# A change to a kernel

A Trainium2 kernel in raw Bass. Each change is traced through the code before it is run; then its result is given, and at the end why.

## The inputs

From the reference program:

~~~python
kernel_name = 'mk_decoder_preln_d1_seqx_r8_8033e1'
~~~

The reference program's inputs, by name, type and shape:

~~~text
x: float32 [8, 256, 128]
ctx_1024: float32 [8, 1601, 128]
fside_BxS2_0: float32 [8, 1601]
L0_attn_WQ_w: float32 [128, 128]
L0_attn_WQ_b: float32 [128]
L0_attn_WK_w: float32 [128, 128]
L0_attn_WK_b: float32 [128]
L0_attn_WV_w: float32 [128, 128]
L0_attn_WV_b: float32 [128]
L0_attn_Wo_w: float32 [128, 128]
L0_attn_Wo_b: float32 [128]
L0_xattn_wq: float32 [128, 128]
L0_xattn_bq: float32 [128]
L0_xattn_wk: float32 [128, 128]
L0_xattn_bk: float32 [128]
L0_xattn_wv: float32 [128, 128]
L0_xattn_bv: float32 [128]
L0_xattn_wo: float32 [128, 128]
L0_xattn_bo: float32 [128]
L0_ffn_gate_w: float32 [8, 128]
L0_ffn_w_gate: float32 [8, 128, 256]
L0_ffn_w_up: float32 [8, 128, 256]
L0_ffn_w_down: float32 [8, 256, 128]
~~~

## The kernel

This version passes the check below. Parts that the changes do not touch are left out, as marked.

~~~python
from contextlib import ExitStack
import numpy as np
import concourse.bass as bass
from concourse import mybir
F32 = mybir.dt.float32
BF16 = mybir.dt.bfloat16
ALU = mybir.AluOpType
ACT = mybir.ActivationFunctionType
AX = mybir.AxisListType
B, T, D, H = 8, 256, 128, 16
DK = D // H
S2 = 1601
E, F = 8, 256
N = B * T
P = 128
NT = N // P
TT = T // P
EPS = 1e-5
SCALE = DK ** -0.5
MASKED = -1e30
G = 4
GJ = 2 * G
# ... lines 23 to 27 left out
VW = DK + 1
K_PART = [1, 2, 1, 2, 1, 3]
Q_PART = [1, 1, 2, 2, 3, 1]
NPROD = len(K_PART)
PROWS = NPROD * DK
MP = 3
KROWS = MP + PROWS
LOG_SHIFT = 20
CK = 512
NC = N // CK
CT = CK // P
def sems(nc, ctx, names):
# ... lines 40 to 46 stand in the diff
            return ctx.enter_context(nc.sbuf_tensor("c_" + name, shape, dt))
        self.wk, self.wv, self.bk, self.bv = sb("wk", [D, D]), sb("wv", [D, D]), sb("bk", [D, 1]), sb("bv", [P, D])
        self.cx = [sb(f"ctx{i}", [D, S2]) for i in range(2)]
# ... lines 50 to 61 stand in the diff
        src = io["ctxT"][:, b * S2:(b + 1) * S2] if isinstance(b, int) else \
            io["ctxT"][:, bass.ds(b * S2, S2)]
# ... lines 64 to 78 stand in the diff
        sp.wait_ge(drained, values_drained)
        sp.dma_start(scr["v"][one].rearrange("o p v -> (o p) v"),
                     self.vb[i][:].rearrange("p g t v -> p (g t v)")).then_inc(self.stored[i], 16)
    def store_log(self, sp, scr):
        sp.wait_ge(self.log_steps, self.LOG_STEPS)
        for j in range(MP):
            for par in range(2):
                sp.dma_start(scr["ks"][:, par, j, :, :],
                             self.lp[j][:].unsqueeze(1).broadcast_to([B, GJ, S2]))\
                  .then_inc(self.stored_log, 16)
    def tensor_keys(self, pe, filled, drained, use, bank, i, half, c):
        if c == 0:
            pe.wait_ge(self.ctx_in[i], half * 16 + 16)
# ... lines 92 to 122 left out
    def scalar_first(self, act, i, half, keys_drained, drained):
        act.wait_ge(drained, keys_drained)
        act.wait_ge(self.stored[i], 16 * self.STORES * (half + 1))
        act.copy(self.kp[i][0][:], self.keys[:]).then_inc(self.first, 1)
    def scalar_second(self, act, i, b):
        act.wait_ge(self.rested, b + 1)
        act.copy(self.kp[i][1][:], self.rest[:]).then_inc(self.second, 1)
    def pool_rest(self, pool, i, b, first):
        pool.wait_ge(self.first, b + 1)
        if not first:
            pool.wait_ge(self.third, b)
        pool.tensor_tensor(self.rest[:], self.keys[:], self.kp[i][0][:], ALU.subtract)\
           .then_inc(self.rested, 1)
    def pool_third(self, pool, i, b):
        pool.wait_ge(self.second, b + 1)
# ... lines 138 to 146 stand in the diff
        for i in range(2):
            pool.memset(self.vb[i][:], 1.0).then_inc(self.ones_set, 1)
        pool.wait_ge(self.log_steps, 1)
        pool.tensor_scalar(self.lw[:], self.lw[:], -LOG_SHIFT * float(np.log(2.0)), None, ALU.add)\
            .then_inc(self.log_steps, 1)
        pool.wait_ge(self.log_steps, 2)
        pool.tensor_copy(self.lp[0][:], self.lw[:]).then_inc(self.log_steps, 1)
        pool.wait_ge(self.log_steps, 3)
        pool.tensor_tensor(self.lrest[:], self.lw[:], self.lp[0][:], ALU.subtract).then_inc(self.log_steps, 1)
        pool.wait_ge(self.log_steps, 4)
        pool.tensor_copy(self.lp[1][:], self.lrest[:]).then_inc(self.log_steps, 1)
        pool.wait_ge(self.log_steps, 5)
        pool.tensor_tensor(self.lrest[:], self.lrest[:], self.lp[1][:], ALU.subtract)\
# ... lines 160 to 165 stand in the diff
        self.mv = ctx.enter_context(nc.sbuf_tensor(tag + "meanvar", [P, NT, 2], F32))
        self.rs = ctx.enter_context(nc.sbuf_tensor(tag + "rstd", [P, NT, 2], F32))
        self.eps = ctx.enter_context(nc.sbuf_tensor(tag + "eps", [P, 1], F32))
        self.stats, self.rooted, self.ready, self.turned, self.out = sems(
            nc, ctx, " ".join(tag + n for n in "stats_s rooted_s ready_s turned_s out_s".split()))
def norm_vector(dve, nm, x, xn):
# ... lines 172 to 180 left out
    for t in range(NT):
        dve.tensor_scalar(xn[:, t, :], x[:, t, :], nm.mv[:, t, 0:1], nm.rs[:, t, 1:2],
                          ALU.subtract, ALU.mult).then_inc(nm.ready, 1)
def norm_scalar_root(act, nm):
    act.wait_ge(nm.stats, 1 + 2 * NT)
    act.activation(nm.rs[:, :, 0], nm.mv[:, :, 1], ACT.Sqrt, bias=nm.eps[:]).then_inc(nm.rooted, 1)
def norm_scalar_out(act, nm, bank2, xnT, c):
    act.wait_ge(nm.turned, c + 1)
    act.copy(xnT[:, c * CK:(c + 1) * CK], bank2[c % 2]).then_inc(nm.out, 1)
def norm_tensor(pe, nm, xn, ident, bank2, c):
    pe.wait_ge(nm.ready, CT * (c + 1))
    if c >= 2:
        pe.wait_ge(nm.out, c - 1)
# ... lines 194 to 223 stand in the diff
                    sp.dma_start(bias[n][:], io["b_" + n]).then_inc(w_in, 16)
# ... lines 225 to 242 stand in the diff
                for c in range(NC):
                    norm_tensor(pe, nm, xn, ident, banks[5:7], c)
                    if c == 0:
                        pe.wait_ge(w_in, 16 * NW)
                    pe.wait_ge(nm.out, c + 1)
                    for i, n in enumerate(names):
                        if c:
                            pe.wait_ge(drained, PC * (c - 1) + i + 1)
                        pe.matmul(banks[i], w[n][:], xnT[:, c * CK:(c + 1) * CK],
                                  start=True, stop=True).then_inc(proj, 1)
                    if c:
                        pe.wait_ge(drained, PC * c)
                    for t in range(CT):
                        mm = pe.matmul(banks[4][:, t * D:(t + 1) * D],
                                       xnT[:, c * CK + t * P:c * CK + (t + 1) * P], wv[:],
                                       start=True, stop=True)
# ... lines 259 to 264 stand in the diff
                    if c + 1 < NC:
                        norm_scalar_out(act, nm, banks[5:7], xnT, c + 1)
                    o = slice(c * CK, (c + 1) * CK)
                    for i in range(2):
                        act.wait_ge(whole, 2 * c + i + 1)
                        act.copy(part[i][0][:, o], turned[i][0][:]).then_inc(first, 1)
                    for i in range(2):
                        act.wait_ge(rest_s, 2 * c + i + 1)
# ... lines 273 to 291 stand in the diff
                    for i in range(2):
                        if c:
                            dve.wait_ge(first, 2 * (c - 1) + i + 1)
                        for s in range(2):
                            n = names[2 * i + s]
                            dve.wait_ge(proj, PC * c + 2 * i + s + 1)
                            dve.scalar_tensor_tensor(
# ... lines 299 to 302 left out
                                op0=ALU.add, op1=ALU.mult).then_inc(drained, 1)
                        dve.wait_ge(drained, PC * c + 2 * i + 2)
                        dve.tensor_tensor(turned[i][0][:], turned[i][0][:], turned[i][1][:], ALU.add)\
                           .then_inc(whole, 1)
# ... lines 307 to 350 left out
def vector_output(dve, filled, drained, use, tiles, bank, x, b):
    n = len(tiles)
    part = x[:, TT * b + tiles[0]:TT * b + tiles[0] + n, :] if isinstance(b, int) else \
# ... lines 354 to 380 left out
def over_pairs(eng, batch):
    batch(0, 0, 0, True, False)
    with eng.Fori(0, B // 2 - 1) as i:
# ... lines 384 to 395 stand in the diff
        wo = sb("wo", [D, D])
        probs = sb("probs", [P, 4, 2, 2 * T])
        nmax, nrest, zero = (sb(n, [P, 2, 2 * GJ]) for n in ("nmax", "nrest", "zero"))
        mparts = sb("mparts", [P, 2, MP, 2 * GJ], BF16)
        mrows = sb("mrows", [4 * MP * GJ, P], BF16)
        ub = [sb(f"u{i}", [P, T]) for i in range(2)]
# ... lines 402 to 409 stand in the diff
        values_in = sems(nc, ctx, "s_values_in0 s_values_in1")
        S = S4.rearrange("p (u c w) -> p u c w", u=2, c=2)
        MC = 2 * GJ * MP
# ... lines 413 to 415 left out
        AFTER = base(B - 1, False) + SRING - SA - 1
        with nc.Block() as block:
# ... lines 418 to 425 stand in the diff
                                 scr["ks_self"][:, :, :, toks].rearrange("c r n t -> (c r) n t"))\
                      .then_inc(load_in[s], 16)
                    for par in range(2):
                        sp.dma_start(qb[s][PROWS * par:PROWS * (par + 1), par, :, :],
                                     scr["qs_self"][par, :, :, toks]).then_inc(load_in[s], 16)
                    vsrc = v_all[:, TT * b:TT * (b + 1)] if isinstance(b, int) else \
                        v_all[:, bass.ds(b * TT, TT)]
                    sp.dma_start(vv[s][:].rearrange("p t h v -> p (t h v)"),
                                 vsrc.rearrange("p t h v -> p (t h v)")).then_inc(values_in[s], 16)
                def maxima_rows(use, s):
                    sp.wait_ge(drained, use + 1)
                    for par in range(2):
# ... lines 438 to 446 stand in the diff
                        load(b + 1, 1 - s)
# ... lines 448 to 453 stand in the diff
                            if kind == "maxima":
                                maxima_rows(n, 1 - s)
# ... lines 456 to 466 stand in the diff
                        pe.wait_ge(drained, use - 2)
                    keys = (qt + 1) * P
                    rows = slice(0, 2 * PROWS)
# ... lines 470 to 477 left out
                def turn_maxima(use, r, nsplit):
                    pe.wait_ge(msplit, nsplit)
# ... lines 480 to 500 left out
                def batch(b, s, half, first, last):
                    n0, rb = b * SU, (SA + 1 if first else SA + 1 + SRING - 3)
                    use, k = base(b, first), 0
                    for u in range(SU):
# ... lines 505 to 524 left out
                        for kind, a in self_ring(u, first, last):
# ... lines 526 to 534 left out
                            elif kind == "context values":
                                context.tensor_values(pe, filled, drained, use + k, ring[r], s, a)
                            elif kind == "sums":
                                if u == 1:
                                    last_sums = use + k
                                tensor_sums(pe, filled, evac, drained, use + k, ring[r], ub[a % 2],
                                            b * G + a + 1 - (G if u == 1 else 0), ident)
                            elif kind == "turn":
                                turned = use + k
                                tensor_turn(pe, filled, drained, use + k, last_sums, a, ring[r], y, ident)
                            else:
                                tensor_output(pe, filled, drained, use + k, turned, a, ring[r],
                                              yT, wo)
                            k += 1
                        if u == 1:
# ... lines 550 to 555 stand in the diff
                            ub[(G - 1) % 2], B * G, ident)
                n = AFTER + 1
                tensor_turn(pe, filled, drained, n, AFTER, range(TT), ring[n % 3], y, ident)
                tensor_output(pe, filled, drained, n + 1, n, range(TT), ring[(n + 1) % 3], yT, wo)
            @block.scalar
            def _(act):
                def evacuate(group, gn, wait):
                    act.wait_ge(valued, gn * 2 + 2)
                    if wait:
                        act.wait_ge(normed, gn - 1)
                    act.copy(ub[group % 2][:], U[:, 0:T]).then_inc(evac, 1)
                def batch(b, s, half, first, last):
                    for u in range(SU):
                        n = b * SU + u
                        act.wait_ge(scored, n + 1)
                        if not (first and u < 4):
                            act.wait_ge(valued, n - 3)
                        w = 2 * (T - (u % 2) * P)
                        act.activation(probs[:, u % 4, :, 0:w], S[:, u % 2, :, 0:w], ACT.Exp)\
                           .then_inc(exped, 1)
                        if u % 2 == 0 and not (first and u == 0):
                            group = u // 2 - 1
                            evacuate(group % G, b * G + group, not (first and u < 6))
                        if u == 2:
# ... lines 580 to 593 stand in the diff
                    pool.wait_ge(msplit, b * 4 + 1)
                    pool.tensor_tensor(nrest[:], nmax[:], mparts[:, :, 0, :], ALU.subtract)\
                        .then_inc(msplit, 1)
                    pool.wait_ge(msplit, b * 4 + 2)
                    pool.tensor_tensor(mparts[:, :, 1, :], nrest[:], zero[:], ALU.add).then_inc(msplit, 1)
                    pool.wait_ge(msplit, b * 4 + 3)
# ... lines 600 to 608 stand in the diff
                    for u in range(SU):
                        for kind, a in self_ring(u, first, last):
                            n = n + 1
                            if kind == "scores" and a == SA - 1:
                                split(b + 1, n)
                    context.pool_third(pool, s, b)
# ... lines 615 to 625 stand in the diff
                    out = nmax[:, par, :].rearrange("p (n q) -> p n q", q=TT)[:, gj:gj + cnt, qt]
                    dve.tensor_reduce(out, ring[r][:].rearrange("p (n k) -> p n k", n=cnt), AX.X,
                                      ALU.max, negate=True).then_inc(drained, 1)
                def maxima_out(use, r, s, half, wait):
                    dve.wait_ge(filled, use + 1)
                    if wait:
                        dve.wait_ge(m_in[s], (half + 1) * 32)
# ... lines 633 to 637 left out
                def batch(b, s, half, first, last):
                    use, rb, k = base(b, first), (SA + 1 if first else SA + 1 + SRING - 3), 0
                    for u in range(SU):
                        for kind, a in self_ring(u, first, last):
# ... lines 642 to 646 left out
                            elif kind == "context keys":
                                context.vector_keys(dve, filled, drained, use + k, ring[r], a, b, first)
                            elif kind == "context values":
                                context.vector_values(dve, filled, drained, use + k, ring[r], s, half, a)
                            elif kind == "sums":
                                vector_sums(dve, filled, normed, drained, use + k,
                                            b * G + a - (G if u == 1 else 0), a, ring[r], rec[a % 2], y)
                            elif kind == "turn":
                                vector_turn(dve, filled, drained, use + k, a, ring[r], yT)
# ... lines 656 to 669 stand in the diff
        w, bias, sbias, bo = sb("w", [D, D]), sb("b", [D, 1]), sb("sb", [D, 1]), sb("bo", [P, D])
        whole = sb("whole", [D, N])
# ... lines 672 to 693 stand in the diff
                    norm_tensor(pe, nm, xn, ident, banks[5:7], c)
                    if c == 0:
                        pe.wait_ge(w_in, 48)
                    pe.wait_ge(nm.out, c + 1)
                    pe.matmul(banks[c], w[:], xnT[:, c * CK:(c + 1) * CK],
                              start=True, stop=True).then_inc(proj, 1)
            @block.scalar
            def _(act):
                norm_scalar_root(act, nm)
                norm_scalar_out(act, nm, banks[5:7], xnT, 0)
                for c in range(NC):
# ... lines 705 to 707 left out
                    act.wait_ge(whole_s, c + 1)
# ... lines 709 to 749 left out
def cross_uses(first, last):
    return sum(len(cross_ring(g, kt, first, last)) for g in range(G) for kt in range(KT))
def over_batches(eng, batch):
    batch(0, True, False)
# ... lines 754 to 765 stand in the diff
        pmax = sb("pmax", [P, 2, 2 * TT, CH])
        nmax, nrest, zero = (sb(n, [P, 2, 2 * TT]) for n in ("nmax", "nrest", "zero"))
        mparts = sb("mparts", [P, 2, MP, 2 * TT], BF16)
# ... lines 769 to 773 left out
        (w_in, set_up, filled, drained, maxed, scored, exped, valued, evac, normed, msplit) = sems(
            nc, ctx, "x_w_in x_set_up x_ring_filled x_ring_drained x_maxed x_scored x_exped x_valued "
                     "x_evac x_normed x_msplit")
        m_in = sems(nc, ctx, "x_max_in0 x_max_in1 x_max_in2 x_max_in3")
        load_in = sems(nc, ctx, "x_load_in0 x_load_in1 x_load_in2 x_load_in3")
        S = S4.rearrange("p (u c w) -> p u c w", u=2, c=2)
        MC = 2 * TT * MP
# ... lines 781 to 787 stand in the diff
            return PRO if first else (b - 1) * UM + PRO + U0
        def start_bank(first):
            return PRO if first else PRO + U0
        AFTER = PRO + U0 + (B - 2) * UM + UL
# ... lines 792 to 804 stand in the diff
                def load(b, g):
                    one = slice(b, b + 1) if isinstance(b, int) else bass.ds(b, 1)
                    toks = slice(b * T, (b + 1) * T) if isinstance(b, int) else bass.ds(b * T, T)
                    sp.dma_start(kb[g][0:2 * KROWS, :, :],
                                 scr["ks"][one, :, :, 2 * g:2 * g + 2, :]
                                 .rearrange("o c r j k -> (o c r) j k")).then_inc(load_in[g], 16)
                    for par in range(2):
                        sp.dma_start(qb[g][KROWS * par + MP:KROWS * (par + 1), par, :, :],
                                     scr["qs"][par, :, 2 * g:2 * g + 2, toks])\
                          .then_inc(load_in[g], 16)
                    sp.dma_start(vv[g][:].rearrange("p t h v -> p (t h v)"),
                                 scr["v"][one, :, g * KT * 4 * VW:(g + 1) * KT * 4 * VW]
                                 .rearrange("o p v -> (o p) v")).then_inc(load_in[g], 16)
                def maxima_rows(use, g):
                    sp.wait_ge(drained, use + 1)
                    for par in range(2):
# ... lines 821 to 831 stand in the diff
                        if not (first and g == 0) and not (last and g > 0):
                            sp.wait_ge(valued, b * UNITS + g * KT)
# ... lines 834 to 837 left out
                                    maxima_rows(n, (g + 1) % G)
                                n = n + 1
# ... lines 840 to 847 stand in the diff
                        pe.wait_ge(drained, use - 2)
                    rows = slice(0, 2 * KROWS)
# ... lines 850 to 852 left out
                def turn_maxima(use, r, groups):
                    pe.wait_ge(msplit, groups * 4)
# ... lines 855 to 858 left out
                def values(n, g, kt, groups):
                    pe.wait_ge(exped, n + 1)
                    if kt == 0 and groups is not None:
                        pe.wait_ge(evac, groups)
# ... lines 863 to 877 left out
                def batch(b, first, last):
                    use, k = base(b, first), 0
                    for g in range(G):
                        pe.wait_ge(m_in[g], (b + 1) * 32)
                        for kt in range(KT):
# ... lines 883 to 891 left out
                            for kind, a in cross_ring(g, kt, first, last):
# ... lines 893 to 900 left out
                                elif kind == "sums":
                                    last_sums = use + k
                                    tensor_sums(pe, filled, evac, drained, use + k, ring[r],
# ... lines 904 to 912 left out
                            if u > 0:
                                pg, pk = divmod(u - 1, KT)
# ... lines 915 to 920 stand in the diff
                            ub[(G - 1) % 2], NG, ident)
                n = AFTER + 1
                tensor_turn(pe, filled, drained, n, AFTER, range(TT), ring[n % 3], y, ident)
                tensor_output(pe, filled, drained, n + 1, n, range(TT), ring[(n + 1) % 3], yT, wo)
            @block.scalar
            def _(act):
                def evacuate(g, units, groups):
                    act.wait_ge(valued, units)
                    if groups is not None:
                        act.wait_ge(normed, groups)
                    act.copy(ub[g % 2][:], U[:, 0:T]).then_inc(evac, 1)
                def batch(b, first, last):
                    for u in range(UNITS):
                        g, kt = divmod(u, KT)
                        m = P if kt < KT - 1 else LAST
                        act.wait_ge(scored, b * UNITS + u + 1)
                        if not (first and u < 4):
                            act.wait_ge(valued, b * UNITS + u - 3)
                        act.activation(probs[0:m, u % 4, :, :], S[0:m, u % 2, :, :], ACT.Exp)\
                           .then_inc(exped, 1)
                        if kt == 0 and not (first and g == 0):
                            evacuate((g - 1) % G, b * UNITS + u, None if first and g < 3 else b * G + g - 2)
                over_batches(act, batch)
# ... lines 944 to 952 stand in the diff
                    pool.wait_ge(msplit, groups * 4 + 1)
                    pool.tensor_tensor(nrest[:], nmax[:], mparts[:, :, 0, :], ALU.subtract)\
                        .then_inc(msplit, 1)
                    pool.wait_ge(msplit, groups * 4 + 2)
                    pool.tensor_tensor(mparts[:, :, 1, :], nrest[:], zero[:], ALU.add).then_inc(msplit, 1)
                    pool.wait_ge(msplit, groups * 4 + 3)
# ... lines 959 to 972 stand in the diff
                        dve.wait_ge(maxed, groups)
                    dve.wait_ge(filled, use + 1)
# ... lines 975 to 1018 left out
def expert_stage(nc, io, scr, banks, x, xn, xnT, ident, out):
    with ExitStack() as ctx:
        def sb(name, shape, dt=F32):
            return ctx.enter_context(nc.sbuf_tensor("e_" + name, shape, dt))
# ... lines 1023 to 1034 left out
        nm = Norm(nc, ctx, "e_n_")
# ... lines 1036 to 1044 left out
        with nc.Block() as block:
            @block.sync
            def _(sp):
# ... lines 1048 to 1057 left out
                def store(c):
                    sp.wait_ge(added, c + 1)
                    dst = out[c * CK:(c + 1) * CK, :] if isinstance(c, int) else out[bass.ds(c * CK, CK), :]
# ... lines 1061 to 1212 left out
def decoder_layer(nc, io, out):
    with ExitStack() as ctx:
        def sb(name, shape, dt=F32):
            return ctx.enter_context(nc.sbuf_tensor(name, shape, dt))
        def scratch(name, shape, dt):
            return nc.dram_tensor(name, shape, dt, kind="Internal").ap()
        scr = {
# ... lines 1220 to 1222 left out
            "ks_self": scratch("scr_ks_self", [2, PROWS, GJ, N], BF16),
            "qs_self": scratch("scr_qs_self", [2, PROWS, GJ, N], BF16),
            "cw": scratch("scr_cw", [E, N], F32),
# ... lines 1226 to 1242 stand in the diff
    perm = np.array([(4 * g + 2 * j + par) * DK + d
                     for par in range(2) for d in range(DK) for g in range(G) for j in range(2)])
    swap = np.array([(e // DK) * DK + (e % DK + DK // 2) % DK for e in perm])
    def row(b):
        return np.broadcast_to(b, (P, D))
    half = DK // 2
# ... lines 1249 to 1254 left out
    scale = np.float32(SCALE)
# ... lines 1256 to 1277 left out
def kernel(**inputs):
# ... lines 1279 to 1281 left out
    arrays, io = {}, {}
    for name, a in _layouts({k: np.asarray(v) for k, v in inputs.items()}).items():
        a = np.ascontiguousarray(a)
        arrays[f"in_{name}"] = a
        io[name] = nc.dram_tensor(f"in_{name}", a.shape, mybir.dt.from_np(a.dtype),
# ... lines 1287 to 1291 left out
~~~

## The check

Each version is built for the chip and then run in the instruction-level simulator with its race detector on. The run must end, and the outputs must be finite and agree with the reference within bounds. A version can fail by a data race, a semaphore race, a deadlock, NaN or inf, wrong values, a read of memory that it has not written, or a refusal by the build. The simulator fills memory that was never written with NaN and refuses most reads of bytes that still belong to an earlier tile.

## Change 1, to the kernel above

~~~diff
--- before.py
+++ after.py
@@ -40,7 +40,6 @@
     return [ctx.enter_context(nc.semaphore(n)) for n in names.split()]
 class Context:
     STORES = NPROD + 1
-    CONSTANTS = 5
     LOG_STEPS = 7
     def __init__(self, nc, ctx):
         def sb(name, shape, dt=F32):
@@ -50,12 +49,12 @@
         self.keys, self.rest = sb("keys", [D, S2]), sb("rest", [D, S2])
         self.kp = [[sb(f"k{i}_{j}", [D, S2], BF16) for j in range(3)] for i in range(2)]
         self.vb = [sb(f"v{i}", [P, G, KT, 4 * VW]) for i in range(2)]
-        self.fw, self.lw, self.lrest = sb("fw", [B, S2]), sb("lw", [B, S2]), sb("lrest", [B, S2])
+        self.lw, self.lrest = sb("lw", [B, S2]), sb("lrest", [B, S2])
         self.lp = [sb(f"lp{j}", [B, S2], BF16) for j in range(MP)]
         self.lbias = sb("lbias", [B, 1])
-        (self.w_in, self.ones_set, self.log_steps, self.whole, self.first, self.rested, self.second,
+        (self.w_in, self.fw_in, self.ones_set, self.log_steps, self.whole, self.first, self.rested, self.second,
          self.third, self.stored_log, in0, in1, st0, st1) = sems(
-            nc, ctx, "c_w_in c_ones_set c_log_steps c_whole c_first c_rested c_second c_third "
+            nc, ctx, "c_w_in c_fw_in c_ones_set c_log_steps c_whole c_first c_rested c_second c_third "
                      "c_stored_log c_ctx_in0 c_ctx_in1 c_stored0 c_stored1")
         self.ctx_in, self.stored = [in0, in1], [st0, st1]
     def load(self, sp, io, b, i):
@@ -64,15 +63,16 @@
         sp.dma_start(self.cx[i][:], src).then_inc(self.ctx_in[i], 16)
     def load_first(self, sp, io):
         for dst, src in ((self.wk, io["xwk"]), (self.bk, io["xbk"]), (self.wv, io["xwv"]),
-                         (self.bv, io["xbv"]), (self.fw, io["weights"])):
+                         (self.bv, io["xbv"])):
             sp.dma_start(dst[:], src).then_inc(self.w_in, 16)
         for i in range(2):
             self.load(sp, io, i, i)
             sp.sem_inc(self.stored[i], 16 * self.STORES)
     def store(self, sp, scr, b, i, drained, values_drained):
         one = slice(b, b + 1) if isinstance(b, int) else bass.ds(b, 1)
-        sp.wait_ge(self.third, b + 1)
-        for r in range(NPROD):
+        ready = {1: self.first, 2: self.second, 3: self.third}
+        for r in sorted(range(NPROD), key=lambda r: K_PART[r]):
+            sp.wait_ge(ready[K_PART[r]], b + 1)
             sp.dma_start(scr["ks"][one, :, MP + DK * r:MP + DK * (r + 1), :, :]
                          .rearrange("o c r n k -> (o c) (r n) k"),
                          self.kp[i][K_PART[r] - 1][:]).then_inc(self.stored[i], 16)
@@ -138,9 +138,9 @@
         pool.tensor_tensor(self.kp[i][2][:], self.rest[:], self.kp[i][1][:], ALU.subtract)\
            .then_inc(self.third, 1)
     def scalar_log(self, act):
-        act.wait_ge(self.w_in, 16 * self.CONSTANTS)
+        act.wait_ge(self.fw_in, 16)
         act.wait_ge(self.ones_set, 1)
-        act.activation(self.lw[:], self.fw[:], ACT.Ln, bias=self.lbias[:], scale=float(2 ** LOG_SHIFT))\
+        act.activation(self.lw[:], self.lw[:], ACT.Ln, bias=self.lbias[:], scale=float(2 ** LOG_SHIFT))\
            .then_inc(self.log_steps, 1)
     def pool_log(self, pool):
         pool.memset(self.lbias[:], 1e-20 * 2 ** LOG_SHIFT).then_inc(self.ones_set, 1)
@@ -160,6 +160,24 @@
             .then_inc(self.log_steps, 1)
         pool.wait_ge(self.log_steps, 6)
         pool.tensor_copy(self.lp[2][:], self.lrest[:]).then_inc(self.log_steps, 1)
+class Stacks:
+    def __init__(self, nc, ctx, tag, slots, keys, queries):
+        self.kb = [ctx.enter_context(nc.sbuf_tensor(f"{tag}_k{i}", keys, BF16)) for i in range(slots)]
+        self.qb = [ctx.enter_context(nc.sbuf_tensor(f"{tag}_q{i}", queries, BF16)) for i in range(slots)]
+        self.stored = sems(nc, ctx, f"{tag}_half_stored0 {tag}_half_stored1")
+        self.filled = ctx.enter_context(nc.semaphore(f"{tag}_filled"))
+        self.fills = 2 * slots
+    def fill(self, dve):
+        for k, q in zip(self.kb, self.qb):
+            dve.memset(k[:], 1.0).then_inc(self.filled, 1)
+            dve.memset(q[:], 0.0).then_inc(self.filled, 1)
+def store_parts(sp, dst, part, parts, ready, half, stored):
+    o = slice(half * N // 2, (half + 1) * N // 2)
+    for r in sorted(range(NPROD), key=lambda r: parts[r]):
+        sem, value = ready[parts[r] - 1]
+        sp.wait_ge(sem, value)
+        sp.dma_start(dst[:, DK * r:DK * (r + 1), :, o].rearrange("c r n t -> c (r n) t"),
+                     part[parts[r] - 1][:, o]).then_inc(stored[half], 16)
 class Norm:
     def __init__(self, nc, ctx, tag):
         self.st = ctx.enter_context(nc.sbuf_tensor(tag + "stats", [P, NT, 6], F32))
@@ -194,30 +212,29 @@
     for t in range(CT):
         mm = pe.transpose(bank2[c % 2][:, t * P:(t + 1) * P], xn[:, CT * c + t, :], ident[:])
     mm.then_inc(nm.turned, 1)
-def self_projection_stage(nc, io, scr, banks, x, xn, xnT, v_all, ident, identb, context):
+def self_projection_stage(nc, io, scr, banks, x, xn, xnT, v_all, bo, U, stacks, ident, identb, context):
     with ExitStack() as ctx:
         def sb(name, shape, dt=F32):
             return ctx.enter_context(nc.sbuf_tensor("p_" + name, shape, dt))
         names = ["q", "q_swap", "k", "k_swap"]
         w = {n: sb("w" + n, [D, D]) for n in names}
         bias = {n: sb("b" + n, [D, 1]) for n in names}
-        wv, bv, bo = sb("wv", [D, D]), sb("bv", [P, D]), sb("bo", [P, D])
+        wv, bv = sb("wv", [D, D]), sb("bv", [P, D])
         rot = {n: sb("rot" + n, [D, T]) for n in names}
         turned = [[sb(f"t{n}{i}", [D, CK]) for i in range(2)] for n in "qk"]
         part = [[sb(f"part{n}{j}", [D, N], BF16) for j in range(3)] for n in "qk"]
         rest = [sb(f"rest{n}", [D, CK]) for n in "qk"]
         nm = Norm(nc, ctx, "p_n_")
-        (w_in, x_in, cst_in, proj, drained, whole, first, rest_s, second, third, biased,
-         stored_self) = sems(
+        (w_in, x_in, cst_in, proj, drained, whole, first, rest_s, second, third, ones_set) = sems(
             nc, ctx, "p_w_in p_x_in p_cst_in p_proj p_drained p_whole p_first p_rest p_second p_third "
-                     "p_biased p_stored")
-        NW = 4 * 3 + 2
+                     "p_ones_set")
+        NW = 4 * 3 + 3
         PC = 5
         with nc.Block() as block:
             @block.sync
             def _(sp):
                 sp.dma_start(x[:], io["x"].rearrange("(t p) d -> p t d", p=P)).then_inc(x_in, 16)
-                sp.dma_start(bo[:], io["sbo"]).then_inc(x_in, 16)
+                sp.dma_start(context.lw[:], io["weights"]).then_inc(context.fw_in, 16)
                 sp.dma_start(ident[:], io["ident"]).then_inc(cst_in, 16)
                 for n in names:
                     sp.dma_start(w[n][:], io["w_" + n]).then_inc(w_in, 16)
@@ -225,18 +242,12 @@
                     sp.dma_start(rot[n][:], io["rot_" + n]).then_inc(w_in, 16)
                 sp.dma_start(wv[:], io["swv"]).then_inc(w_in, 16)
                 sp.dma_start(bv[:], io["sbv"]).then_inc(w_in, 16)
+                sp.dma_start(bo[:], io["sbo"]).then_inc(w_in, 16)
                 context.load_first(sp, io)
                 for half in range(2):
-                    sp.wait_ge(third, 2 * 2 * (half + 1))
-                    b0, nb = half * B // 2, B // 2
-                    for which, dst, parts in ((0, "qs_self", Q_PART), (1, "ks_self", K_PART)):
-                        for r in range(NPROD):
-                            src = part[which][parts[r] - 1]
-                            sp.dma_start(
-                                scr[dst][:, DK * r:DK * (r + 1), :, b0 * T:(b0 + nb) * T]
-                                .rearrange("c r n t -> c (r n) t"),
-                                src[:, b0 * T:(b0 + nb) * T]).then_inc(stored_self, 16)
-                sp.wait_ge(stored_self, 16 * 2 * 2 * NPROD)
+                    ready = [(sem, 2 * NC // 2 * (half + 1)) for sem in (first, second, third)]
+                    store_parts(sp, scr["qs_self"], part[0], Q_PART, ready, half, stacks.stored)
+                    store_parts(sp, scr["ks_self"], part[1], K_PART, ready, half, stacks.stored)
             @block.tensor
             def _(pe):
                 pe.wait_ge(cst_in, 16)
@@ -259,6 +270,7 @@
                     mm.then_inc(proj, 1)
             @block.scalar
             def _(act):
+                context.scalar_log(act)
                 norm_scalar_root(act, nm)
                 norm_scalar_out(act, nm, banks[5:7], xnT, 0)
                 for c in range(NC):
@@ -273,19 +285,18 @@
                         act.copy(part[i][1][:, o], rest[i][:]).then_inc(second, 1)
             @block.gpsimd
             def _(pool):
-                pool.memset(v_all[:], 1.0).then_inc(biased, 1)
-                pool.wait_ge(nm.ready, NT)
-                pool.wait_ge(x_in, 32)
-                pool.tensor_tensor(x[:], x[:], bo[:].unsqueeze(1).broadcast_to([P, NT, D]), ALU.add)\
-                    .then_inc(biased, 1)
+                pool.memset(v_all[:], 1.0).then_inc(ones_set, 1)
+                context.pool_log(pool)
             @block.vector
             def _(dve):
-                dve.wait_ge(x_in, 32)
+                stacks.fill(dve)
+                dve.memset(U, 0.0)
+                dve.wait_ge(x_in, 16)
                 norm_vector(dve, nm, x, xn)
                 dve.wait_ge(cst_in, 16)
                 dve.tensor_copy(identb[:], ident[:])
                 dve.wait_ge(w_in, 16 * NW)
-                dve.wait_ge(biased, 1)
+                dve.wait_ge(ones_set, 1)
                 steps = 0
                 for c in range(NC):
                     o = slice(c * CK, (c + 1) * CK)
@@ -384,12 +395,11 @@
         batch(i * 2 + 1, 1, i, False, False)
         batch(i * 2 + 2, 0, i + 1, False, False)
     batch(B - 1, 1, B // 2 - 1, False, True)
-def self_attention_stage(nc, io, scr, ring, S4, U, x, v_all, ident, identb, context):
+def self_attention_stage(nc, io, scr, ring, S4, U, x, v_all, bo, stacks, next_stacks, ident, identb, context):
     with ExitStack() as ctx:
         def sb(name, shape, dt=F32):
             return ctx.enter_context(nc.sbuf_tensor("s_" + name, shape, dt))
-        kb = [sb(f"k{i}", [P, GJ, T], BF16) for i in range(2)]
-        qb = [sb(f"q{i}", [P, 2, GJ, T], BF16) for i in range(2)]
+        kb, qb = stacks.kb, stacks.qb
         vv = [sb(f"v{i}", [P, TT, H, VW]) for i in range(2)]
         mask32 = sb("mask32", [P, 2, P])
         mask = sb("mask", [P, 2, 4, P], BF16)
@@ -402,8 +412,8 @@
         rec = [sb(f"rec{i}", [P, TT, 4]) for i in range(2)]
         y = sb("y", [P, TT, D])
         yT = sb("yT", [D, TT, P])
-        (w_in, set_up, filled, drained, scored, exped, valued, evac, normed, msplit, m0, m1) = sems(
-            nc, ctx, "s_w_in s_set_up s_ring_filled s_ring_drained s_scored s_exped s_valued s_evac "
+        (w_in, wo_in, ones_in, biased, set_up, filled, drained, scored, exped, valued, evac, normed, msplit, m0, m1) = sems(
+            nc, ctx, "s_w_in s_wo_in s_ones_in s_biased s_set_up s_ring_filled s_ring_drained s_scored s_exped s_valued s_evac "
                      "s_normed s_msplit s_max_in0 s_max_in1")
         m_in = [m0, m1]
         load_in = sems(nc, ctx, "s_load_in0 s_load_in1")
@@ -418,8 +428,6 @@
             @block.sync
             def _(sp):
                 sp.dma_start(mask32[:], io["masks"]).then_inc(w_in, 16)
-                sp.dma_start(wo[:], io["swo"]).then_inc(w_in, 16)
-                sp.wait_ge(set_up, 8)
                 def load(b, s):
                     toks = slice(b * T, (b + 1) * T) if isinstance(b, int) else bass.ds(b * T, T)
                     sp.dma_start(kb[s][0:2 * PROWS, :, :],
@@ -438,9 +446,19 @@
                         row = 2 * PROWS + MP * par
                         sp.dma_start(qb[s][row:row + MP, par, :, :].rearrange("p j q -> p (j q)"),
                                      mrows[MC * par:MC * (par + 1), :]).then_inc(m_in[s], 16)
+                per_half = 16 * 2 * NPROD
+                sp.wait_ge(stacks.stored[0], per_half)
                 load(0, 0)
                 load(1, 1)
+                sp.dma_start(wo[:], io["swo"]).then_inc(wo_in, 16)
                 maxima_rows(SA, 0)
+                sp.wait_ge(next_stacks.filled, next_stacks.fills)
+                for q in next_stacks.qb:
+                    for par in range(2):
+                        sp.dma_start(q[KROWS * par:KROWS * par + MP, par, :, :]
+                                     .rearrange("p j q -> p (j q)"), next_stacks.kb[0][0:MP, 0, 0:2 * T])\
+                          .then_inc(ones_in, 16)
+                sp.wait_ge(stacks.stored[1], per_half)
                 def batch(b, s, half, first, last):
                     if not first and not last:
                         sp.wait_ge(valued, SU * b)
@@ -448,6 +466,8 @@
                         context.load(sp, io, b + 1, 1 - s)
                     if not first:
                         context.store(sp, scr, b - 1, 1 - s, drained, base(b, False))
+                    if last:
+                        context.store_log(sp, scr)
                     n = base(b, first)
                     for u in range(SU):
                         for kind, a in self_ring(u, first, last):
@@ -456,11 +476,10 @@
                             n = n + 1
                 over_pairs(sp, batch)
                 context.store(sp, scr, B - 1, 1, drained, AFTER)
-                context.store_log(sp, scr)
+                sp.wait_ge(ones_in, 16 * 2 * G)
             @block.tensor
             def _(pe):
-                pe.wait_ge(w_in, 32)
-                pe.wait_ge(set_up, 8)
+                pe.wait_ge(set_up, 3)
                 def scores_rows(use, r, s, a, wait):
                     par, qt, gj, cnt = self_banks()[a]
                     if wait:
@@ -550,6 +569,7 @@
                             pe.wait_ge(values_in[s], (half + 1) * 16)
                         if u > 0:
                             values(n0 + u - 1, u - 1, s, None if first and u == 1 else b * G + (u - 1) // 2)
+                pe.wait_ge(wo_in, 16)
                 over_pairs(pe, batch)
                 values(B * SU - 1, SU - 1, 1, None)
                 tensor_sums(pe, filled, evac, drained, AFTER, ring[AFTER % 3],
@@ -580,14 +600,10 @@
                             context.scalar_first(act, s, half, base(b, first) + (4 if first else 5), drained)
                         if u == 4:
                             context.scalar_second(act, s, b)
-                context.scalar_log(act)
                 over_pairs(act, batch)
                 evacuate(G - 1, B * G - 1, True)
             @block.gpsimd
             def _(pool):
-                for i in range(2):
-                    pool.memset(kb[i][:], 1.0).then_inc(set_up, 1)
-                    pool.memset(qb[i][:], 0.0).then_inc(set_up, 1)
                 def split(b, use):
                     pool.wait_ge(drained, use)
                     pool.tensor_tensor(mparts[:, :, 0, :], nmax[:], zero[:], ALU.add).then_inc(msplit, 1)
@@ -600,9 +616,10 @@
                     pool.tensor_tensor(mparts[:, :, 2, :], nrest[:], mparts[:, :, 1, :], ALU.subtract)\
                         .then_inc(msplit, 1)
                 pool.memset(zero[:], 0.0).then_inc(set_up, 1)
-                pool.wait_ge(set_up, 8)
+                pool.tensor_tensor(x[:], x[:], bo[:].unsqueeze(1).broadcast_to([P, NT, D]), ALU.add)\
+                    .then_inc(biased, 1)
+                pool.wait_ge(set_up, 3)
                 split(0, SA)
-                context.pool_log(pool)
                 def batch(b, s, half, first, last):
                     context.pool_rest(pool, s, b, first)
                     n = base(b, first)
@@ -615,11 +632,11 @@
                 over_pairs(pool, batch)
             @block.vector
             def _(dve):
-                dve.memset(U[:], 0.0).then_inc(set_up, 1)
-                dve.wait_ge(w_in, 32)
+                dve.wait_ge(w_in, 16)
                 for i in range(2):
                     dve.tensor_copy(mask[:, i, :, :], mask32[:, i, :].unsqueeze(1)
                                     .broadcast_to([P, 4, P])).then_inc(set_up, 1)
+                next_stacks.fill(dve)
                 def row_max(use, r, a):
                     par, qt, gj, cnt = self_banks()[a]
                     dve.wait_ge(filled, use + 1)
@@ -656,14 +673,14 @@
                             else:
                                 vector_output(dve, filled, drained, use + k, a, ring[r], x, b - 1)
                             k += 1
-                dve.wait_ge(context.ones_set, 3)
+                dve.wait_ge(biased, 1)
                 over_pairs(dve, batch)
                 vector_sums(dve, filled, normed, drained, AFTER, B * G - 1, G - 1, ring[AFTER % 3],
                             rec[(G - 1) % 2], y)
                 n = AFTER + 1
                 vector_turn(dve, filled, drained, n, range(TT), ring[n % 3], yT)
                 vector_output(dve, filled, drained, n + 1, range(TT), ring[(n + 1) % 3], x, B - 1)
-def query_stage(nc, io, scr, banks, x, xn, xnT, ident):
+def query_stage(nc, io, scr, banks, x, xn, xnT, stacks, ident):
     with ExitStack() as ctx:
         def sb(name, shape, dt=F32):
             return ctx.enter_context(nc.sbuf_tensor("q_" + name, shape, dt))
@@ -672,22 +689,16 @@
         part = [sb(f"part{j}", [D, N], BF16) for j in range(3)]
         rest = [sb(f"rest{i}", [D, CK]) for i in range(2)]
         nm = Norm(nc, ctx, "q_n_")
-        (w_in, scaled, proj, first, whole_s, rest_s, second, third, biased, stored_q) = sems(
-            nc, ctx, "q_w_in q_scaled q_proj q_first q_whole q_rest q_second q_third q_biased q_stored")
+        (w_in, scaled, proj, first, whole_s, rest_s, second, third, biased) = sems(
+            nc, ctx, "q_w_in q_scaled q_proj q_first q_whole q_rest q_second q_third q_biased")
         with nc.Block() as block:
             @block.sync
             def _(sp):
                 for dst, src in ((w, io["xwq"]), (bias, io["xbq"]), (bo, io["xbo"])):
                     sp.dma_start(dst[:], src).then_inc(w_in, 16)
                 for half in range(2):
-                    sp.wait_ge(third, 2 * (half + 1))
-                    b0, nb = half * B // 2, B // 2
-                    for r in range(NPROD):
-                        sp.dma_start(
-                            scr["qs"][:, DK * r:DK * (r + 1), :, b0 * T:(b0 + nb) * T]
-                            .rearrange("c r n t -> c (r n) t"),
-                            part[Q_PART[r] - 1][:, b0 * T:(b0 + nb) * T]).then_inc(stored_q, 16)
-                sp.wait_ge(stored_q, 16 * 2 * NPROD)
+                    ready = [(sem, NC // 2 * (half + 1)) for sem in (first, second, third)]
+                    store_parts(sp, scr["qs"], part, Q_PART, ready, half, stacks.stored)
             @block.tensor
             def _(pe):
                 for c in range(NC):
@@ -754,12 +765,11 @@
     with eng.Fori(1, B - 1) as b:
         batch(b, False, False)
     batch(B - 1, False, True)
-def cross_attention_stage(nc, io, scr, ring, S4, U, x, ident, identb, context):
+def cross_attention_stage(nc, io, scr, ring, S4, U, x, stacks, ident, identb, context):
     with ExitStack() as ctx:
         def sb(name, shape, dt=F32):
             return ctx.enter_context(nc.sbuf_tensor("x_" + name, shape, dt))
-        kb = [sb(f"k{i}", [P, 2, S2], BF16) for i in range(G)]
-        qb = [sb(f"q{i}", [P, 2, 2, T], BF16) for i in range(G)]
+        kb, qb = stacks.kb, stacks.qb
         vv = [sb(f"v{i}", [P, KT, 4, VW]) for i in range(G)]
         wo = sb("wo", [D, D])
         probs = sb("probs", [P, 4, 2, 2 * T])
@@ -781,7 +791,6 @@
         NL = 4
         UNITS = G * KT
         PRO = 2 * XA + 1
-        WI = 1 + 2 * G
         U0, UM, UL = cross_uses(True, False), cross_uses(False, False), cross_uses(False, True)
         assert UM % 3 == 0
         def base(b, first):
@@ -792,13 +801,6 @@
         with nc.Block() as block:
             @block.sync
             def _(sp):
-                sp.dma_start(wo[:], io["xwo"]).then_inc(w_in, 16)
-                sp.wait_ge(set_up, 2 * G + 2)
-                for i in range(G):
-                    for par in range(2):
-                        sp.dma_start(qb[i][KROWS * par:KROWS * par + MP, par, :, :]
-                                     .rearrange("p j q -> p (j q)"), kb[G - 1][0:MP, 0, 0:2 * T])\
-                          .then_inc(w_in, 16)
                 for i in range(2):
                     sp.wait_ge(context.stored[i], 16 * context.STORES * (B // 2 + 1))
                 sp.wait_ge(context.stored_log, 16 * 2 * MP)
@@ -821,11 +823,12 @@
                         row = 2 * KROWS + MP * par
                         sp.dma_start(qb[g][row:row + MP, par, :, :].rearrange("p j q -> p (j q)"),
                                      mrows[MC * par:MC * (par + 1), :]).then_inc(m_in[g], 16)
-                for g in range(G - 1):
+                sp.wait_ge(stacks.stored[0], 16 * NPROD)
+                for g in range(G):
                     load(0, g)
+                sp.dma_start(wo[:], io["xwo"]).then_inc(w_in, 16)
                 maxima_rows(XA, 0)
-                sp.wait_ge(w_in, 16 * WI)
-                load(0, G - 1)
+                sp.wait_ge(stacks.stored[1], 16 * NPROD)
                 def batch(b, first, last):
                     n = base(b, first)
                     for g in range(G):
@@ -840,8 +843,6 @@
                 over_batches(sp, batch)
             @block.tensor
             def _(pe):
-                pe.wait_ge(w_in, 16 * WI)
-                pe.wait_ge(set_up, 2 * G + 2)
                 def scores_rows(use, r, g, a, wait):
                     j, qt, c, par = cross_banks()[a]
                     if wait:
@@ -915,6 +916,7 @@
                                 values(b * UNITS + u - 1, pg, pk, None if first and pg == 0 else b * G + pg)
                             elif not first:
                                 values(b * UNITS - 1, G - 1, KT - 1, None)
+                pe.wait_ge(w_in, 16)
                 over_batches(pe, batch)
                 values(B * UNITS - 1, G - 1, KT - 1, None)
                 tensor_sums(pe, filled, evac, drained, AFTER, ring[AFTER % 3],
@@ -944,9 +946,6 @@
                 evacuate(G - 1, B * UNITS, NG - 2)
             @block.gpsimd
             def _(pool):
-                for i in range(G):
-                    pool.memset(kb[i][:], 1.0).then_inc(set_up, 1)
-                    pool.memset(qb[i][:], 0.0).then_inc(set_up, 1)
                 def split(groups):
                     pool.wait_ge(maxed, groups + 1)
                     pool.tensor_tensor(mparts[:, :, 0, :], nmax[:], zero[:], ALU.add).then_inc(msplit, 1)
@@ -959,14 +958,13 @@
                     pool.tensor_tensor(mparts[:, :, 2, :], nrest[:], mparts[:, :, 1, :], ALU.subtract)\
                         .then_inc(msplit, 1)
                 pool.memset(zero[:], 0.0).then_inc(set_up, 1)
-                pool.wait_ge(set_up, 2 * G + 2)
+                pool.wait_ge(set_up, 1)
                 split(0)
                 split(1)
                 with pool.Fori(2, NG) as group:
                     split(group)
             @block.vector
             def _(dve):
-                dve.memset(U[:], 0.0).then_inc(set_up, 1)
                 def row_max(use, r, a, groups):
                     j, qt, c, par = cross_banks()[a]
                     if a == 0 and groups is not None:
@@ -1226,17 +1224,21 @@
         }
         x, xn, xnT = sb("x", [P, NT, D]), sb("xn", [P, NT, D]), sb("xnT", [D, N])
         ident, identb = sb("ident", [P, P]), sb("identb", [P, P], BF16)
-        v_all = sb("v_all", [P, NT, H, VW])
+        v_all, bo = sb("v_all", [P, NT, H, VW]), sb("self_bo", [P, D])
+        self_stacks = Stacks(nc, ctx, "s", 2, [P, GJ, T], [P, 2, GJ, T])
         S4 = ctx.enter_context(nc.psum_tensor("S4", [P, 4 * 512], F32))
         ring = [ctx.enter_context(nc.psum_tensor(f"ring{i}", [P, 512], F32)) for i in range(3)]
         U = ctx.enter_context(nc.psum_tensor("U", [P, 512], F32))
         banks = [S4[:, 512 * i:512 * (i + 1)] for i in range(4)] + [r[:] for r in ring] + [U[:]]
         with ExitStack() as held:
             context = Context(nc, held)
-            self_projection_stage(nc, io, scr, banks, x, xn, xnT, v_all, ident, identb, context)
-            self_attention_stage(nc, io, scr, ring, S4[:], U, x, v_all, ident, identb, context)
-            query_stage(nc, io, scr, banks, x, xn, xnT, ident)
-            cross_attention_stage(nc, io, scr, ring, S4[:], U, x, ident, identb, context)
+            self_projection_stage(nc, io, scr, banks, x, xn, xnT, v_all, bo, U[:],
+                                  self_stacks, ident, identb, context)
+            cross_stacks = Stacks(nc, held, "x", G, [P, 2, S2], [P, 2, 2, T])
+            self_attention_stage(nc, io, scr, ring, S4[:], U, x, v_all, bo, self_stacks, cross_stacks,
+                                 ident, identb, context)
+            query_stage(nc, io, scr, banks, x, xn, xnT, cross_stacks, ident)
+            cross_attention_stage(nc, io, scr, ring, S4[:], U, x, cross_stacks, ident, identb, context)
         expert_stage(nc, io, scr, banks, x, xn, xnT, ident, out)
 def _layouts(a):
     c = np.ascontiguousarray
~~~

### Trace

1. Hunks in order.
- `Context`: `CONSTANTS` and `fw` go, `fw_in` is new, and `load_first` sends four DMAs on `w_in`.
- `store`: a wait per part on `first`, `second` or `third`.
- `scalar_log`: Ln in place on `lw` after `fw_in`.
- New `Stacks` (`kb`, `qb`, `stored`, `filled`) and `store_parts`.
- Projection stage: `bo` is passed in, `NW` is 15, `x_in` gets one DMA, and the final `stored_self` wait goes. The log chain, the stack fill and the `U` memset move here; the `bo` add leaves.
- Self attention: shared stacks, new `wo_in`, `ones_in`, `biased`; `set_up` target 3; ones rows for the cross `qb`; `store_log` in the last batch.
- Query stage: `store_parts`, final `stored_q` wait removed.
- Cross attention: shared stacks, fills and `U` memset removed, waits on `stacks.stored`.
- `decoder_layer`: `self_bo`, `self_stacks` and `cross_stacks` live longer.

2. Is `Context.CONSTANTS` still used? `scalar_log` no longer names it. No printed line waits on `context.w_in` any more; lines 92 to 122 are left out. The semaphore now ends at 64, not 80; no printed line waits for 80.

3. SBUF at the new peak, per partition. `cross_stacks` is entered into `held` after the projection stage, so it is live in self attention. KT is defined in lines left out; 1601 keys in tiles of 128 give 13.
- Global: `x`, `xn`, `xnT` 24576; `ident`, `identb` 768; `v_all` 16·16·9·4 = 9216; `bo` 512; self `kb` 2·4096, `qb` 2·8192 = 24576. Sum 59648.
- Context: constants 1540; `cx` 12808; `keys`, `rest` 12808; `kp` 6·3202 = 19212; `vb` 2·4·13·36·4 = 14976; `lw`, `lrest` 12808; `lp` 9606; `lbias` 4. Sum 83762.
- Cross stacks: 4·6404 + 4·2048 = 33808. Running total 177218.
- Self stage: `vv` 2304, `mask32` 1024, `mask` 2048, `wo` 512, `probs` 16384, `nmax`, `nrest`, `zero` 384, `mparts` 192, `mrows` 256, `ub` 2048, `rec` 64, `y` and `yT` 2048. Sum 27264.
- Total 204482 against about 212992 usable: 8.5 KB spare.
- Projection stage: 143410 plus about 44500. Query stage: 177218 plus about 26200. Cross stage: 177218 plus `vv` 7488, `probs` 16384 and smaller tiles, about 207000, with lines 769 to 773 left out. The printed tiles fit.

4. Projection counts. `w_in` receives 12 + `wv` + `bv` + `bo` = 15 DMAs, matching `NW = 4 * 3 + 3`. `x_in` receives one, matching `dve.wait_ge(x_in, 16)`. `ready` uses `2 * NC // 2 * (half + 1)` = 4, then 8. `first` rises twice per chunk in ScalarE order, so 4 means chunks 0 and 1, tokens 0 to 1023, which is slice `o` of half 0. The old wait on `third` was also 4 and 8. In the query stage `NC // 2 * (half + 1)` gives 2 and 4, the old values. `stored[half]` reaches 12·16 = 192 = `per_half`, and 6·16 = 96 for the cross stacks.

5. The log chain. `act.wait_ge(self.ones_set, 1)` follows the `lbias` memset, the first increment from one engine. `lw` is written by `io["weights"]` and read after `fw_in` 16. GpSimd then steps on `log_steps` 1 to 6. VectorE waits on GpSimd's `v_all` memset in the printed `dve.wait_ge(ones_set, 1)`; whether it waits on GpSimd again later in the stage is in lines left out. GpSimd depends only on the Ln, which depends on a DMA and on the `lbias` memset that GpSimd issues before it, so no cycle forms.

6. The removed `sp.wait_ge(stored_self, 16 * 2 * 2 * NPROD)`. It did two jobs: it ordered the DRAM writes before the loads, and it held the block open until the DMAs had finished reading `part`. The first job is taken over: `stacks.stored[0]` before `load(0, 0)` and `load(1, 1)`, and `stacks.stored[1]` before `over_pairs`, so batches 4 to 7 are covered. The second job has no successor. `part` belongs to the stage's `ExitStack` and is released when the function returns, while twelve DMAs of half 1, issued last, may still be reading `part[..][:, 1024:2048]`. The Trainium skill, DMA: Bandwidth & Descriptors, states that only the full completion count of its semaphore shows a DMA done. The printed lines do not show a block end waiting for DMA completion.

7. Who writes the released bytes? The allocator's placement is not printed; with stacked allocation from the freed base, the projection stage holds weights and `rot` up to about 7200, `turned` to about 15400, and `part` from about 15400 to 40000. The cross stacks take 0 to 33808, the self stage's tiles follow. `next_stacks.fill(dve)` runs `dve.memset(k[:], 1.0)` and `dve.memset(q[:], 0.0)` over all 33808 bytes after only `dve.wait_ge(w_in, 16)`. That wait covers the `mask32` DMA. The same skill page states that completion is not FIFO per issuing engine, so it says nothing of the earlier stores. VectorE never waits on `stacks.stored` before the fill. Offsets 15400 to 33800 are both read by the stores and written by the memsets, with nothing between them. The `mask32` DMA, issued before `sp.wait_ge(stacks.stored[0], per_half)`, lands near 36100, inside the last `part` tiles as well. This is a write-after-read race on SBUF.

8. The query stage repeats the pattern. `stored_q` is no longer awaited, `part` (about 9700 to 22000 from the base) is released, and the cross stage loads `vv` and `wo` after `stacks.stored[0]` only. `vv` covers 0 to 7488 and `probs` follows over `part`. The first Exp needs `m_in[0]` from `maxima_rows(XA, 0)`, issued before `sp.wait_ge(stacks.stored[1], 16 * NPROD)`, so it can write `probs` while half 1 stores are unordered. A second race, met later.

9. Self attention counts. `set_up` gets two mask copies and `zero`: 3, and both waiters ask for the full 3. `next_stacks.fills` is 8, one per memset. `ones_in` gets 4·2·16 = 128 = `16 * 2 * G`, awaited before the stage ends, so the ones rows read from `kb[0]` precede `load(0, 0)` of the cross stage. `biased` 1 precedes every `vector_output` on `x`. The dropped `ones_set` 3 wait, the self stack fill and `bo` rest on the block boundary, and `bo` landed under `w_in` 240.

10. `U`. The memset is fp32 from VectorE, a legal PSUM write; the printed projection lines use `banks[0]` to `banks[6]`, not `U`. The cross stage loses its memset, and its matmul flags are in lines left out (863 to 877), so that point stays open.

11. `context.store`. Sorted parts are 1, 1, 1, 2, 2, 3, each after its producer's count `b + 1`; `stored[i]` still gains 7·16 per batch. `store_log` needs `log_steps` 7, reached a stage earlier, and writes rows 0 to 2 of `scr["ks"]`, apart from the rows from `MP` up.

12. Weighing. Space fits and the printed semaphore counts agree. The first fault is that of step 7: at the start of self attention, writes to `mask32` and the cross stacks fall on bytes that unawaited `store_parts` DMAs read. The missing order holds on every schedule. Step 8 comes later, and step 10 is only possible. The forecast is a data race, unless the block end itself waits for outstanding DMAs.

Verdict before the run: it fails with a data race (chance of passing: 36 in 100).

### Result

The version failed with a data race.

~~~text
RaceCondition: Single-core race (core 0)
WRITE(s_mask32) without proper synchronization with prior op READ(p_partk2) that updates s_half_stored0 to 192, but this WRITE only waited on s_half_stored0 >= 0. Both are SDMA packets (numbered per (queue, engine) ring, over the whole run, in the order their producers registered them): prior is packets on HWDGE queue of SP (qSPDynamicHW) engines 0,1 (#35 on engine 0); current is packets on HWDGE queue of SP (qSPDynamicHW) engines 0,1,2,3,4,5,6,7,8,9,10,11,12,13,14,15 (#48 on engine 0): the two DMAs spray these bytes over their engines differently (or the simulator does not know which engine m [cut]
Prior Instruction I-101 :  SP DMACopy wait:S[p_third]>=4 out=[dt.bfloat16@scr_ks_self_set+655360:[[786432, 2], [2048, 64], [1, 1024]]] in=[dt.bfloat16@p_partk2_set:[[2048, 128], [1, 1], [1, 1024]]] queue=qSPDynamicHW mode=Copy oob_is_err=True cce_op=AluOpType.bypass single_packet=False ant_dge_precooked=False  update:S[s_half_stored0]+=16
Current Instruction I-461 :  SP DMACopy out=[dt.float32@s_mask32_set:[[256, 128], [1, 256]]] in=[dt.float32@in_masks_set:[[256, 128], [1, 256]]] queue=qSPDynamicHW mode=Copy oob_is_err=True cce_op=AluOpType.bypass single_packet=False ant_dge_precooked=True  update:S[s_w_in]+=16
~~~

## Trying a fix

Step 7 found this: the `s_mask32` DMA, I-461, overwrites `p_partk2` while I-101, the half-0 store that takes `s_half_stored0` to 192, may still read it. Both stored counts must complete before `part` is released; step 8's query stage needs the same with 96.

~~~diff
--- before.py
+++ after.py
@@ -249,4 +249,6 @@
                     store_parts(sp, scr["qs_self"], part[0], Q_PART, ready, half, stacks.stored)
                     store_parts(sp, scr["ks_self"], part[1], K_PART, ready, half, stacks.stored)
+                for done in stacks.stored:
+                    sp.wait_ge(done, 16 * 2 * NPROD)
             @block.tensor
             def _(pe):
@@ -700,4 +702,6 @@
                     ready = [(sem, NC // 2 * (half + 1)) for sem in (first, second, third)]
                     store_parts(sp, scr["qs"], part, Q_PART, ready, half, stacks.stored)
+                for done in stacks.stored:
+                    sp.wait_ge(done, 16 * NPROD)
             @block.tensor
             def _(pe):
~~~

Each stage now keeps its block open until both halves are stored, so no DMA still reads `part` when the next stage's tiles take its bytes. The targets, 192 and 96 per half, equal the increments sent, so the waits can end. The later waits on the same counts become redundant but harmless. No space is added. The remaining risk is a fault further on that the early stop hid, likely in left-out lines around `U` or the context constants. Chance of passing: 84 in 100.

The patched version passed the check.

The pass confirms that ending both blocks on the full stored counts removes the reported race; this version was not run on a chip. The patch cures the fault. It gives up the overlap of half 1's stores with the next stage's start and makes the later waits on `stacks.stored` redundant; those could go. The query-stage hunk was not run alone, and the try's claim that this stage needs it does not follow from step 8. The query stores have the shape of I-101, so they run on engines 0 and 1. The maxima DMAs that the first Exp awaits through `m_in[0]` are issued later on the same queue, and their 3 and 12 rows put them on engines 0 to 2. Within one ring a later packet's write comes after an earlier packet's read, so that Exp comes after the stores' reads of `part`. This is worked out from the printed shapes and assumed offsets, not shown by a run.

## Why change 1 failed

The Trainium skill, DMA: Bandwidth & Descriptors, gives the rule: nothing orders DMAs across the 16 engines, and only the full semaphore count shows that all of a DMA's data has landed. Before the change, `sp.wait_ge(stored_self, 16 * 2 * 2 * NPROD)` kept the projection block open until all 24 stores had read `part`. By that rule a chip is exposed too: a late store could copy mask bytes into `scr["ks_self"]`.

The trace in hindsight. Steps 6 and 7 decided it. Stacked offsets put `mask32` at 33808 + 2304 = 36112, inside half 0 of `p_partk2` (35856 to 37904). Step 6 named only half 1's stores; the reported one is half 0's. Step 8 is inexact in "`part` (about 9700 to 22000 from the base)": 512 + 4 + 4 + 512 + 8192 gives 9224 to 21512, before padding. Step 7's race of the memsets is false. The message puts the stores on engines 0 and 1 and `mask32` behind them on engine 0's ring, #48 after #35. Stores of the same shape share those rings, so `w_in` at 16 comes after their reads, and the fill waits for it. What races is `mask32` itself, whose packets on the other engines nothing orders after the reads. Step 12 repeats the error for the cross stacks, and step 8's second race falls by the same rule. Half 1 of the projection stores still needs its wait: by the assumed offsets `vv` (33808 to 36112) and `wo` (39184 to 39696) land on half 1 of `p_partk1` and `p_partk2`, and their loads wait for `stacks.stored[0]` alone. Step 3 works out its "new peak" for self attention, but its own figure for the cross stage, about 207000, is higher than 204482. Steps 7 and 8 guessed the placement; 2, 3, 5 and 10 rested on left-out lines, 9 on the block boundary. The message settles that the block end does not await SP's DMAs in the simulator. The pass of the patched version settles space, `CONSTANTS` and the dropped `U` memset, the last for the simulator only.

To carry over. When a wait on a store's completion semaphore moves from the end of a stage into the next one, check whether it also guarded the store's SBUF source. List every write in the next stage, by DMA or engine, that can land on the released tile ahead of the moved wait, and ask what else orders it after the store's read. Between two DMAs that SP issues, without a wait, the later DMA's write is ordered after that read only where both DMAs move the shared bytes on the same engine's ring; where they spray these bytes over their engines differently, it is not.
